# A change to a kernel

A Trainium2 kernel in Tile for eight cores. Each change is traced through the code before it is run; then its result is given, and at the end why.

## The inputs

From the reference program:

~~~python
kernel_name = 'mk_decoder_postln_d1_seqx_r8_98181a'
~~~

The reference program's inputs, by name, type and shape, before any split over the cores:

~~~text
x: bfloat16 [16, 128, 128]
ctx_1024: bfloat16 [16, 128, 128]
L0_attn_Wq: bfloat16 [128, 128]
L0_attn_bq: bfloat16 [128]
L0_attn_Wk: bfloat16 [128, 128]
L0_attn_bk: bfloat16 [128]
L0_attn_Wv: bfloat16 [128, 128]
L0_attn_bv: bfloat16 [128]
L0_attn_Wo: bfloat16 [128, 128]
L0_attn_bo: bfloat16 [128]
L0_attn_rel_k: bfloat16 [41, 8]
L0_attn_rel_v: bfloat16 [41, 8]
L0_xattn_Wq: bfloat16 [128, 128]
L0_xattn_bq: bfloat16 [128]
L0_xattn_Wk: bfloat16 [128, 128]
L0_xattn_bk: bfloat16 [128]
L0_xattn_Wv: bfloat16 [128, 128]
L0_xattn_bv: bfloat16 [128]
L0_xattn_Wo: bfloat16 [128, 128]
L0_xattn_bo: bfloat16 [128]
L0_ffn_router_w: bfloat16 [128, 8]
L0_ffn_router_b: bfloat16 [8]
L0_ffn_sw1: bfloat16 [128, 256]
L0_ffn_sb1: bfloat16 [256]
L0_ffn_sw2: bfloat16 [256, 128]
L0_ffn_sb2: bfloat16 [128]
L0_ffn_rw1: bfloat16 [8, 128, 256]
L0_ffn_rb1: bfloat16 [8, 256]
L0_ffn_rw2: bfloat16 [8, 256, 128]
L0_ffn_rb2: bfloat16 [8, 128]
~~~

## The kernel

This version passes the check below.

~~~python
import concourse.bass as bass
from concourse import mybir
BF = mybir.dt.bfloat16
F32 = mybir.dt.float32
I32 = mybir.dt.int32
ACTF = mybir.ActivationFunctionType
ALU = mybir.AluOpType
EN = mybir.EngineType
EPS = 1e-5
SCALE = 8.0 ** -0.5
ALL = [list(range(8))]
def input_shard_spec():
    s = (("core_a", "core_b", "hbm"), None, None)
    return {"x": s, "ctx_1024": s}
def V(t, p0, np_, off, dims):
    pst = t.ap[0][0]
    return bass.AP(t.tensor, t.offset + p0 * pst + off, [[pst, np_]] + [list(d) for d in dims])
def kernel(tc, ins, outs):
    nc = tc.nc
    out = outs[0][:, :, :]
    g_ = lambda k: ins[k][tuple(slice(None) for _ in ins[k].shape)]
    A = "L0_attn_"
    X = "L0_xattn_"
    FF = "L0_ffn_"
    sb = tc.alloc_tile_pool(name="sb", bufs=1)
    dr = tc.alloc_tile_pool(name="dr", bufs=1, space=bass.MemoryType.DRAM)
    psp = tc.alloc_tile_pool(name="ps", bufs=1, space=bass.MemoryType.PSUM)
    def st(shape, dt, name):
        return sb.tile(shape, dt, name=name)
    def ps(shape, dt, bank, name):
        return psp.tile(shape, dt, offset=bank * 2048, name=name)
    sy, gp, ve, sc = nc.sync, nc.gpsimd, nc.vector, nc.scalar
    AX = mybir.AxisListType.X
    def mm(o, lhsT, rhs, start, stop):
        nc.tensor.matmul(o, lhsT=lhsT, rhs=rhs, start=start, stop=stop, skip_group_check=True)
    col = lambda k: g_(k).rearrange("(n o) -> n o", o=1)
    bc = lambda k: g_(k).rearrange("(o n) -> o n", o=1).to_broadcast([128, g_(k).shape[0]])
    xt = st([128, 2, 128], BF, "xt")
    ctxt = st([128, 2, 128], BF, "ctxt")
    W = st([128, 8, 128], BF, "W")
    bcol = st([128, 4], BF, "bcol")
    bbc = st([128, 4, 128], BF, "bbc")
    relk_in = st([41, 8], BF, "relk_in")
    V2 = st([128, 128, 9], BF, "V2")
    rw_in = st([128, 8], BF, "rw_in")
    rbb_in = st([128, 8], BF, "rbb_in")
    rw = st([128, 8], BF, "rw")
    rbb = st([128, 8], BF, "rbb")
    b1p = st([128, 128], BF, "b1p")
    rb2p = st([128, 128], BF, "rb2p")
    w1 = st([128, 9, 256], BF, "w1")
    w2 = st([128, 9, 2, 128], BF, "w2")
    ones = st([128, 512], BF, "ones")
    relv = dr.tile([255, 9], BF, name="relv")
    rv = g_(A + "rel_v")
    ident = st([128, 128], BF, "ident")
    m16 = st([128, 16], F32, "m16")
    M16 = st([128, 16, 64], BF, "M16")
    m4 = st([128, 4], F32, "m4")
    mj = st([128, 4], F32, "mj")
    mb = st([128, 2], F32, "mb")
    mneg = st([128, 128], BF, "mneg")
    vx = st([128, 2, 16, 9], BF, "vx")
    vS = st([128, 2, 16, 9], BF, "vS")
    wgtP = [st([128, 128], BF, f"wgtP{u}") for u in range(2)]
    def prologue_loads():
        ve.memset(ones[:], 1.0)
        gp.memset(ident[:], 1.0)
        gp.affine_select(out=ident[:], in_=ident[:], pattern=[[-1, 128]], compare_op=ALU.is_equal,
                         fill=0.0, base=0, channel_multiplier=1)
        gp.memset(m16[:], 1.0)
        gp.affine_select(out=m16[:], in_=m16[:], pattern=[[-8, 16]], compare_op=ALU.is_ge,
                         fill=0.0, base=0, channel_multiplier=1)
        gp.affine_select(out=m16[:], in_=m16[:], pattern=[[8, 16]], compare_op=ALU.is_ge,
                         fill=0.0, base=7, channel_multiplier=-1)
        sy.dma_start(out=xt[:], in_=g_("x").rearrange("b q e -> q b e"))
        sc.dma_start(out=W[:, 0, :], in_=g_(A + "Wq"))
        sy.dma_start(out=W[:, 1, :], in_=g_(A + "Wk"))
        sc.dma_start(out=relk_in[:], in_=g_(A + "rel_k"))
        sy.dma_start(out=bcol[:, 0:1], in_=col(A + "bq"))
        sy.dma_start(out=bcol[:, 1:2], in_=col(A + "bk"))
        sy.dma_start(out=W[:, 2, :], in_=g_(A + "Wv"))
        sy.dma_start(out=W[:, 3, :], in_=g_(A + "Wo"))
        gp.dma_start(out=relv[107:148, 0:8], in_=rv)
        gp.dma_start(out=relv[0:107, 0:8], in_=rv[0:1, :].to_broadcast([107, 8]))
        gp.dma_start(out=relv[148:255, 0:8], in_=rv[40:41, :].to_broadcast([107, 8]))
        gp.dma_start(out=relv[:, 8:9].rearrange("r o -> o r"), in_=ones[0:1, 0:255])
        sy.dma_start(out=bbc[:, 0, :], in_=bc(A + "bv"))
        sy.dma_start(out=ctxt[:], in_=g_("ctx_1024").rearrange("b q e -> q b e"))
        sy.dma_start(out=W[:, 5, :], in_=g_(X + "Wk"))
        sy.dma_start(out=W[:, 6, :], in_=g_(X + "Wv"))
        sy.dma_start(out=W[:, 4, :], in_=g_(X + "Wq"))
        sy.dma_start(out=W[:, 7, :], in_=g_(X + "Wo"))
        sy.dma_start(out=V2[:].rearrange("k q d -> k (q d)"),
                     in_=bass.AP(relv.tensor, relv.offset, [[9, 128], [1, 128 * 9]]))
        ve.tensor_copy(out=M16[:], in_=V(m16, 0, 128, 0, [[1, 16], [0, 64]]))
        ve.tensor_reduce(out=m4[:], in_=m16[:].rearrange("p (a i) -> p i a", i=4), axis=AX, op=ALU.add)
        for s in range(4):
            ve.tensor_reduce(out=mj[:, s:s + 1], in_=m16[:, 4 * (3 - s):4 * (3 - s) + 4], axis=AX, op=ALU.add)
        ve.tensor_reduce(out=mb[:], in_=m16[:].rearrange("p (a b c) -> p b a c", b=2, c=2),
                         axis=mybir.AxisListType.XY, op=ALU.add)
        gp.memset(b1p[:], 0.0)
        gp.memset(rb2p[:], 0.0)
        gp.memset(mneg[:], 0.0)
        gp.affine_select(out=mneg[:], in_=mneg[:], pattern=[[1, 128]], compare_op=ALU.is_ge,
                         fill=-1e30, base=0, channel_multiplier=-1)
    def late_loads():
        gp.memset(vS[:], 1.0)
        gp.memset(vx[:], 1.0)
        for u in range(2):
            gp.memset(wgtP[u][:], 0.0)
            gp.memset(wgtP[u][:, 8:9], 1.0)
        gp.dma_start(out=bcol[:, 2:3], in_=col(X + "bq"))
        gp.dma_start(out=bcol[:, 3:4], in_=col(X + "bk"))
        gp.dma_start(out=bbc[:, 2, :], in_=bc(X + "bv"))
        gp.dma_start(out=bbc[:, 1, :], in_=bc(A + "bo"))
        gp.dma_start(out=bbc[:, 3, :], in_=bc(X + "bo"))
        sy.dma_start(out=rw_in[:], in_=g_(FF + "router_w"))
        sy.dma_start(out=rbb_in[:], in_=bc(FF + "router_b"))
        gp.tensor_scalar(out=rw[:], in0=rw_in[:], scalar1=0.5, scalar2=None, op0=ALU.mult)
        gp.tensor_scalar(out=rbb[:], in0=rbb_in[:], scalar1=0.5, scalar2=None, op0=ALU.mult)
        sy.dma_start(out=b1p[0:16, :], in_=g_(FF + "rb1").rearrange("e (c n) -> (e c) n", c=2))
        sy.dma_start(out=b1p[16:18, :], in_=g_(FF + "sb1").rearrange("(c n) -> c n", c=2))
        sy.dma_start(out=rb2p[0:8, :], in_=g_(FF + "rb2"))
        sy.dma_start(out=rb2p[8:9, :], in_=g_(FF + "sb2").rearrange("(o n) -> o n", o=1))
        sy.dma_start(out=w1[:, 8, :], in_=g_(FF + "sw1"))
        rw1 = g_(FF + "rw1").rearrange("e d h -> d e h")
        rw2 = g_(FF + "rw2").rearrange("e (c h) d -> h e c d", c=2)
        for k in range(2):
            s_ = slice(4 * k, 4 * k + 4)
            sy.dma_start(out=w1[:, s_, :], in_=rw1[:, s_, :])
        sy.dma_start(out=w2[:, 8, :, :], in_=g_(FF + "sw2").rearrange("(c h) d -> h c d", c=2))
        for e in range(8):
            sy.dma_start(out=w2[:, e, :, :], in_=rw2[:, e])
    def warm(n, bank):
        t = ps([128, 512], F32, bank, "warm")
        for _ in range(n):
            mm(t[:], ident_w[:], ones[:], True, True)
    ident_w = ones[:, 0:128]
    def idle(bank, n, m=512):
        t = ps([128, 512], F32, bank, "idle")
        for _ in range(n):
            mm(t[:, 0:m], ident_w[:], ones[:, 0:m], True, True)
    xT = st([128, 2, 128], BF, "xT")
    WT = st([128, 8, 128], BF, "WT")
    relk = st([41, 16, 8], BF, "relk")
    relp = st([128, 256], BF, "relp")
    kS = st([128, 2, 128], BF, "kS")
    qT = st([128, 2, 2, 64], BF, "qT")
    qB = st([128, 2, 16, 2, 64], BF, "qB")
    q_p = [None, None]
    def proj_self():
        xT_p = ps([128, 2, 128], BF, 0, "xT_p")
        for b in range(2):
            nc.tensor.transpose(xT_p[:, b, :], xt[:, b, :], ident[:])
        ve.tensor_copy(out=xT[:], in_=xT_p[:])
        WTa_p = ps([128, 2, 128], BF, 1, "WTa_p")
        for i in range(2):
            nc.tensor.transpose(WTa_p[:, i, :], W[:, i, :], ident[:])
            sc.copy(out=WT[:, i, :], in_=WTa_p[:, i, :])
        ve.tensor_copy(out=relk[:], in_=V(relk_in, 0, 41, 0, [[0, 16], [1, 8]]))
        for u in range(2):
            q_p[u] = ps([128, 2, 64], F32, 4 + u, f"q_p{u}")
            mm(q_p[u][:], WT[:, 0, :], xT[:, :, 64 * u:64 * u + 64], True, True)
        k_p = ps([128, 2, 128], F32, 6, "k_p")
        mm(k_p[:].rearrange("p b q -> p (b q)"), WT[:, 1, :], xT[:].rearrange("e b q -> e (b q)"), True, True)
        relp_p = ps([128, 41], F32, 2, "relp_p")
        mm(relp_p[:], relk[:].rearrange("r h d -> r (h d)"), ident[0:41, 0:41], True, True)
        sc.activation(kS[:], k_p[:], ACTF.Identity, bias=bcol[:, 1:2])
        sc.copy(out=relp[:, 107:148], in_=relp_p[:])
        gp.tensor_copy(out=relp[:, 0:107], in_=relp[:, 107:108].to_broadcast([128, 107]))
        gp.tensor_copy(out=relp[:, 148:256], in_=relp[:, 147:148].to_broadcast([128, 108]))
        for u in range(2):
            ve.tensor_scalar(out=qT[:, u], in0=q_p[u][:], scalar1=bcol[:, 0:1], scalar2=None, op0=ALU.add)
            for i in range(2):
                ve.tensor_tensor(out=V(qB, 0, 128, 2048 * u + 32 * i, [[128, 16], [64, 2], [1, 32]]),
                                 in0=V(qT, 0, 128, 128 * u + 32 * i, [[0, 16], [64, 2], [1, 32]]),
                                 in1=V(M16, 0, 128, 32 * i, [[64, 16], [0, 2], [1, 32]]), op=ALU.mult)
    def prep_v_T():
        t = ps([128, 2, 128], BF, 6, "WTv_p")
        for i in range(2):
            nc.tensor.transpose(t[:, i, :], W[:, 2 + i, :], ident[:])
        sc.copy(out=WT[:, 2:4, :], in_=t[:])
    def prep_v():
        v_p = ps([128, 2, 128], F32, 7, "v_p")
        for b in range(2):
            mm(v_p[:, b, :], xT[:, b, :], WT[:, 2, :], b == 0, True)
        ve.tensor_tensor(out=vS[:, :, :, 0:8], in0=v_p[:].rearrange("p b (h d) -> p b h d", d=8),
                         in1=V(bbc, 0, 128, 0, [[0, 2], [8, 16], [1, 8]]), op=ALU.add)
    WoR = st([128, 8, 8, 16], BF, "WoR")
    Wo2 = st([128, 8, 2, 128], BF, "Wo2")
    def prep_wo_a():
        sc.copy(out=WoR[:], in_=V(W, 0, 128, 3 * 128, [[1, 8], [0, 8], [8, 16]]))
    def prep_wo_b():
        t = ps([128, 8, 128], BF, 6, "Wo2_p")
        for d in range(8):
            nc.tensor.transpose(t[:, d, :], WoR[:, d].rearrange("p a h -> p (a h)"), ident[:])
        sc.activation(Wo2[:, :, 0, :], t[:], ACTF.Copy, scale=mb[:, 0:1])
        ve.tensor_scalar(out=Wo2[:, :, 1, :], in0=t[:], scalar1=mb[:, 1:2], scalar2=None, op0=ALU.mult)
    ctxT = st([128, 2, 128], BF, "ctxT")
    kX = st([128, 2, 128], BF, "kX")
    def prep_x_a():
        t = ps([128, 6, 128], BF, 4, "WTx_p")
        for b in range(2):
            nc.tensor.transpose(t[:, b, :], ctxt[:, b, :], ident[:])
        for i in (1, 2, 0, 3):
            nc.tensor.transpose(t[:, 2 + i, :], W[:, 4 + i, :], ident[:])
        sc.copy(out=ctxT[:], in_=t[:, 0:2])
        sc.copy(out=WT[:, 4:8, :], in_=t[:, 2:6])
    def prep_x_b():
        t2 = ps([128, 2, 2, 128], F32, 5, "kvx_p")
        mm(t2[:, 0].rearrange("p b q -> p (b q)"), WT[:, 5, :], ctxT[:].rearrange("e b q -> e (b q)"), True, True)
        mm(t2[:, 1], ident[:], V(bbc, 0, 128, 256, [[0, 2], [1, 128]]), False, False)
        for b in range(2):
            mm(t2[:, 1, b, :], ctxT[:, b, :], WT[:, 6, :], False, True)
        sc.activation(kX[:], t2[:, 0], ACTF.Identity, bias=bcol[:, 3:4])
        sc.copy(out=vx[:, :, :, 0:8], in_=t2[:, 1].rearrange("p b (h d) -> p b h d", d=8))
    class Unit:
        def __init__(s, u, sfx=""):
            s.u, s.sfx, s.b0 = u, sfx + str(u), 4 * u
            s.P = s.st([128, 64, 32], BF, "P")
        def st(s, shape, dt, name):
            return st(shape, dt, name + "_" + s.sfx)
        def ps(s, shape, dt, k, name):
            return ps(shape, dt, s.b0 + k, name + "_" + s.sfx)
        def scores(s, j):
            u = s.u
            S = s.ps([128, 16, 32], F32, j, f"S{j}")
            for b in range(2):
                mm(V(S, 0, 128, 16 * b, [[1, 16], [32, 16]]), kS[:, b, :], qB[:, u, :, b, 16 * j:16 * j + 16], b == 0, False)
            for qq in range(16):
                q = 64 * u + 16 * j + qq
                mm(S[:, qq, :], relp[:, 127 - q:255 - q], V(qB, 0, 128, 2048 * u + 16 * j + qq, [[64, 2], [128, 16]]),
                   False, qq == 15)
            sc.activation(s.P[:, 16 * j:16 * j + 16, :], S[:], ACTF.Exp, scale=SCALE)
        def rel_mm(s, k):
            if k == 0:
                s.B = [s.ps([128, 8, 4, 9], F32, i, f"B{i}") for i in range(2)]
            for g in range(8):
                mm(s.B[k][:, g], s.P[:, 32 * k + 4 * g:32 * k + 4 * g + 4, :].rearrange("k q m -> k (q m)"),
                   V(V2, 0, 128, 9 * (124 - 64 * s.u - 32 * k - 4 * g), [[1, 36]]), g == 0, True)
        def rel_norm(s):
            rB = s.st([128, 16], F32, "rB")
            s.Bn = s.st([128, 64, 8], BF, "Bn")
            rm = s.st([128, 4, 16], F32, "rm")
            for k in range(2):
                ve.reciprocal(out=rB[:, 8 * k:8 * k + 8], in_=s.B[k][:, :, 0, 8])
                yield
            ve.tensor_tensor(out=rm[:], in0=V(rB, 0, 128, 0, [[0, 4], [1, 16]]),
                             in1=V(mj, 0, 128, 0, [[1, 4], [0, 16]]), op=ALU.mult)
            yield
            for k in range(2):
                ve.tensor_tensor(out=V(s.Bn, 0, 128, 256 * k + 24, [[-8, 4], [32, 8], [1, 8]]),
                                 in0=V(s.B[k], 0, 128, 0, [[9, 4], [36, 8], [1, 8]]),
                                 in1=V(rm, 0, 128, 8 * k, [[16, 4], [1, 8], [0, 8]]), op=ALU.mult)
                yield
        def val_mm(s):
            s.O = s.ps([128, 16, 2, 9], F32, 2, "O")
            for h in range(16):
                mm(s.O[:, h], V(s.P, 0, 128, h, [[16, 128]]), vS[:, :, h, :], h == 0, h == 15)
        def norm(s, O, tag):
            rO = s.st([128, 16], F32, "rO" + tag)
            ve.reciprocal(out=rO[:], in_=O[:, :, 0, 8])
            yield
            s.On = s.st([128, 2, 16, 8], BF, "On" + tag)
            ve.tensor_tensor(out=s.On[:], in0=V(O, 0, 128, 0, [[9, 2], [18, 16], [1, 8]]),
                             in1=V(rO, 0, 128, 0, [[0, 2], [1, 16], [0, 8]]), op=ALU.mult)
            yield
        def r1_pre(s):
            u = s.u
            s.r = s.ps([128, 128], F32, 3, "r1")
            mm(s.r[:], ident[:], bbc[:, 1, :], True, False)
            for b in range(2):
                mm(s.r[64 * b:64 * b + 64], xT[:, b, 64 * u:64 * u + 64], ident[:], False, False)
        def r1_rel(s):
            for d in range(8):
                for b in range(2):
                    mm(s.r[64 * b:64 * b + 64], V(s.Bn, 0, 128, d, [[8, 64]]), Wo2[:, d, b, :], False, False)
        def onT(s, bank, tag, eng):
            t = s.ps([128, 2, 128], BF, bank, "OT_p" + tag)
            for b in range(2):
                nc.tensor.transpose(t[:, b], s.On[:, b].rearrange("p h d -> p (h d)"), ident[:])
            s.OT = s.st([128, 2, 64], BF, "OT" + tag)
            eng(out=s.OT[:], in_=V(t, 0, 128, 0, [[129, 2], [2, 64]]))
            yield
        def r_out(s, w):
            mm(s.r[:], s.OT[:].rearrange("p b q -> p (b q)"), WT[:, w, :], False, True)
        def ln(s, dst, tag):
            r = s.r
            stats = s.st([128, 6], F32, "st" + tag)
            mv = s.st([128, 2], F32, "mv" + tag)
            ve.bn_stats(out=stats[:], in_=r[:])
            yield
            ve.bn_aggr(out=mv[:], in_=stats[:])
            yield
            vv = s.st([128, 1], F32, "ve" + tag)
            w = s.st([128, 1], F32, "w" + tag)
            a = s.st([128, 1], F32, "a" + tag)
            ve.tensor_scalar(out=vv[:], in0=mv[:, 1:2], scalar1=EPS, scalar2=64.0 / 9.0, op0=ALU.add, op1=ALU.mult)
            yield
            ve.tensor_scalar(out=w[:].bitcast(I32), in0=vv[:].bitcast(I32), scalar1=-0.5, scalar2=float(0x5F3759DF),
                             op0=ALU.mult, op1=ALU.add)
            yield
            ve.scalar_tensor_tensor(out=a[:], in0=w[:], scalar=vv[:], in1=w[:], op0=ALU.mult, op1=ALU.mult)
            yield
            ve.scalar_tensor_tensor(out=a[:], in0=a[:], scalar=-10.0 / 3.0, in1=a[:], op0=ALU.add, op1=ALU.mult)
            yield
            ve.scalar_tensor_tensor(out=a[:], in0=a[:], scalar=5.0, in1=w[:], op0=ALU.add, op1=ALU.mult)
            yield
            ve.tensor_scalar(out=dst, in0=r[:], scalar1=mv[:, 0:1], scalar2=a[:], op0=ALU.subtract, op1=ALU.mult)
            yield
        def ln1(s):
            s.x1 = s.st([128, 128], BF, "x1")
            return s.ln(s.x1[:], "a")
        def x1_T(s):
            t = s.ps([128, 128], BF, 2, "x1T_p")
            nc.tensor.transpose(t[:], s.x1[:], ident[:])
            s.x1T = s.st([128, 128], BF, "x1T")
            ve.tensor_copy(out=s.x1T[:], in_=t[:])
        def xq(s):
            qp = s.ps([128, 128], F32, 2, "xq_p")
            mm(qp[:], WT[:, 4, :], s.x1T[:], True, True)
            s.qX = s.st([128, 4, 128], BF, "qX")
            ve.scalar_tensor_tensor(out=s.qX[:], in0=V(qp, 0, 128, 0, [[0, 4], [1, 128]]), scalar=bcol[:, 2:3],
                                    in1=V(m4, 0, 128, 0, [[1, 4], [0, 128]]), op0=ALU.add, op1=ALU.mult)
        def xmask(s, gs):
            if 0 in gs:
                s.XS = {}
            for g in gs:
                s.XS[g] = s.ps([128, 2, 4, 64], F32, g, f"XS{g}")
                mm(s.XS[g][:], ident[:], V(mneg, 0, 128, 64 * s.u, [[0, 8], [1, 64]]), True, False)
        def xs(s, gs):
            for g in gs:
                pr = slice(32 * g, 32 * g + 32)
                for b in range(2):
                    mm(s.XS[g][:, b], kX[pr, b, :], s.qX[pr, :, 64 * b:64 * b + 64], False, b == 1)
        def xexp(s, gs):
            if 0 in gs:
                s.PX = s.st([128, 4, 4, 64, 2], BF, "PX")
            for g in gs:
                sc.activation(V(s.PX, 0, 128, 512 * g, [[1, 2], [128, 4], [2, 64]]), s.XS[g][:], ACTF.Exp, scale=SCALE)
        def xo(s, gs):
            if 0 in gs:
                s.XO = s.ps([128, 16, 2, 9], F32, 0, "XO")
            for g in gs:
                for h in range(4 * g, 4 * g + 4):
                    mm(s.XO[:, h], s.PX[:, g, h % 4].rearrange("k q b -> k (q b)"), vx[:, :, h, :], h == 0, False)
        def r2_pre(s):
            s.r = s.ps([128, 128], F32, 2, "r2")
            mm(s.r[:], ident[:], bbc[:, 3, :], True, False)
            mm(s.r[:], ident[:], s.x1[:], False, False)
        def ln2(s):
            s.x2 = s.st([128, 128], BF, "x2")
            return s.ln(s.x2[:], "b")
        def x2_T(s):
            t = s.ps([128, 128], BF, 3, "x2T_p")
            nc.tensor.transpose(t[:], s.x2[:], ident[:])
            s.x2T = s.st([128, 128], BF, "x2T")
            ve.tensor_copy(out=s.x2T[:], in_=t[:])
        def router_mm(s):
            s.lg = s.ps([128, 8], F32, 3, "lg")
            mm(s.lg[:], s.x2T[:], rw[:], True, False)
            mm(s.lg[:], ident[:], rbb[:], False, True)
        def router(s):
            lg = s.lg
            m8 = s.st([128, 8], F32, "m8")
            ve.max(out=m8[:], in_=lg[:])
            yield
            th = s.st([128, 8], F32, "th")
            sc.activation(th[:], lg[:], ACTF.Tanh, scale=-1.0, bias=m8[:, 0:1])
            mk = s.st([128, 8], F32, "mk")
            ve.tensor_scalar(out=mk[:], in0=lg[:], scalar1=m8[:, 1:2], scalar2=None, op0=ALU.is_ge)
            yield
            om = s.st([128, 8], F32, "om")
            ve.tensor_scalar(out=om[:], in0=th[:], scalar1=-1.0, scalar2=-1.0, op0=ALU.mult, op1=ALU.add)
            yield
            ve.reciprocal(out=om[:], in_=om[:])
            yield
            ex = s.st([128, 8], F32, "ex")
            sm = s.st([128, 1], F32, "sm")
            ve.scalar_tensor_tensor(out=ex[:], in0=th[:], scalar=-1.0, in1=om[:], op0=ALU.add, op1=ALU.mult,
                                    accum_out=sm[:])
            yield
            ve.reciprocal(out=sm[:], in_=sm[:])
            yield
            ve.scalar_tensor_tensor(out=wgtP[s.u][:, 0:8], in0=ex[:], scalar=sm[:], in1=mk[:], op0=ALU.mult, op1=ALU.mult)
            yield
        def wb_mm(s):
            s.wb = s.ps([128, 8, 128], BF, 2, "wb_p")
            w = wgtP[s.u]
            for e in range(8):
                nc.tensor.transpose(s.wb[:, e, :], w[:, e:e + 1].to_broadcast([128, 128]), ident[:])
            wT_p = s.ps([128, 128], BF, 3, "wT_p")
            nc.tensor.transpose(wT_p[:], w[:], ident[:])
            s.wT = s.st([128, 128], BF, "wT")
            ve.tensor_copy(out=s.wT[:], in_=wT_p[:])
        CH = [[16, 17, 0, 1], [2, 3, 4, 5], [6, 7, 8, 9], [10, 11, 12, 13], [14, 15]]
        def h_bias(s, k):
            c = s.CH[k]
            if k == 0:
                s.h = [None] * 5
                s.G = s.st([128, 18, 128], BF, "G")
                s.Gs = s.st([128, 16, 128], BF, "Gs")
            s.h[k] = s.ps([128, 4, 128], F32, k % 2, f"h{k}")
            if k == 0:
                mm(s.h[k][:, 0:2], b1p[:], V(ident, 0, 128, 16, [[1, 2], [0, 128]]), True, False)
                mm(s.h[k][:, 2:4], b1p[:], V(ident, 0, 128, 0, [[1, 2], [0, 128]]), False, False)
            else:
                mm(s.h[k][:, 0:len(c)], b1p[:], V(ident, 0, 128, c[0], [[1, len(c)], [0, 128]]), True, False)
        def h_mm(s, k):
            c = s.CH[k]
            for i, n in enumerate(c):
                mm(s.h[k][:, i, :], w1[:, n // 2, 128 * (n % 2):128 * (n % 2) + 128], s.x2T[:], False, i == len(c) - 1)
        def gelu(s, k):
            c = s.CH[k]
            if k == 0:
                sc.activation(s.G[:, 16:18], s.h[k][:, 0:2], ACTF.Gelu)
                sc.activation(s.G[:, 0:2], s.h[k][:, 2:4], ACTF.Gelu)
            else:
                sc.activation(s.G[:, c[0]:c[0] + len(c)], s.h[k][:, 0:len(c)], ACTF.Gelu)
        def gs(s, k):
            c = s.CH[k][2:] if k == 0 else s.CH[k]
            n, e, m = c[0], c[0] // 2, len(c) // 2
            ve.tensor_tensor(out=s.Gs[:, n:n + 2 * m].rearrange("p (e c) t -> p e c t", c=2),
                             in0=s.G[:, n:n + 2 * m].rearrange("p (e c) t -> p e c t", c=2),
                             in1=V(s.wb, 0, 128, 128 * e, [[128, m], [0, 2], [1, 128]]), op=ALU.mult)
        def y_pre(s):
            s.r = s.ps([128, 128], F32, 3, "y")
            mm(s.r[:], ident[:], s.x2[:], True, False)
            mm(s.r[:], s.wT[:], rb2p[:], False, False)
        def down(s, k):
            for n in s.CH[k]:
                e, c = divmod(n, 2)
                mm(s.r[:], (s.G if e == 8 else s.Gs)[:, n, :], w2[:, e, c, :], False, n == 15)
        def ln3(s):
            return s.ln(fin[:, s.u, :], "c")
    fin = st([128, 2, 128], BF, "fin")
    def run(*gens):
        gens = list(gens)
        while gens:
            for g in list(gens):
                try:
                    next(g)
                except StopIteration:
                    gens.remove(g)
    def act_table(func):
        t = st([128, 1], F32, "tbl")
        sc.activation(t[:], m16[:, 0:1], func)
    cp_a = lambda out, in_: sc.copy(out=out, in_=in_)
    cp_v = lambda out, in_: ve.tensor_copy(out=out, in_=in_)
    with tc.manual_schedule(engines={EN.PE, EN.Activation, EN.DVE, EN.Pool}):
        prologue_loads()
        warm(7, 7)
        proj_self()
        late_loads()
        prep_v_T()
        prep_wo_a()
        a, c = Unit(0), Unit(1)
        a.scores(0)
        a.scores(1)
        prep_v()
        a.scores(2)
        a.scores(3)
        prep_wo_b()
        c.scores(0)
        c.scores(1)
        a.rel_mm(0)
        a.rel_mm(1)
        a.val_mm()
        run(a.rel_norm())
        prep_x_a()
        c.scores(2)
        a.r1_pre()
        a.r1_rel()
        prep_x_b()
        run(a.norm(a.O, "a"))
        c.scores(3)
        run(a.onT(0, "a", cp_v))
        idle(1, 1)
        c.rel_mm(0)
        a.r_out(3)
        c.rel_mm(1)
        c.val_mm()
        c.r1_pre()
        run(a.ln1(), c.rel_norm())
        run(c.norm(c.O, "a"))
        a.xmask([0, 1])
        c.r1_rel()
        a.x1_T()
        a.xmask([3])
        a.xq()
        run(c.onT(0, "a", cp_a))
        idle(5, 1)
        c.r_out(3)
        a.xs([0, 1, 3])
        a.xmask([2])
        a.xs([2])
        a.xexp([0, 1, 3, 2])
        run(c.ln1())
        c.xmask([0, 1])
        idle(6, 2)
        c.x1_T()
        c.xmask([3])
        c.xq()
        a.xo([0, 1, 3])
        c.xs([0, 1, 3])
        c.xmask([2])
        c.xs([2])
        a.xo([2])
        a.r2_pre()
        run(a.norm(a.XO, "b"))
        c.xexp([0, 1, 3, 2])
        act_table(ACTF.Gelu)
        run(a.onT(1, "b", cp_v))
        idle(3, 1)
        a.r_out(7)
        c.xo([0])
        idle(3, 1)
        c.xo([1])
        idle(3, 1)
        c.xo([3])
        idle(3, 1)
        c.xo([2])
        run(a.ln2())
        c.r2_pre()
        run(c.norm(c.XO, "b"))
        a.x2_T()
        a.h_bias(0)
        a.router_mm()
        a.h_mm(0)
        run(c.onT(1, "b", cp_v))
        a.h_bias(1)
        c.r_out(7)
        a.h_mm(1)
        run(c.ln2(), a.router())
        a.gelu(0)
        a.gelu(1)
        c.h_bias(0)
        c.h_bias(1)
        a.wb_mm()
        c.x2_T()
        c.router_mm()
        c.h_mm(0)
        a.y_pre()
        a.h_bias(2)
        a.h_mm(2)
        a.gelu(2)
        c.h_mm(1)
        run(c.router())
        a.gs(0)
        a.down(0)
        a.gs(1)
        a.down(1)
        a.h_bias(3)
        a.h_mm(3)
        a.gelu(3)
        c.gelu(0)
        c.gelu(1)
        a.h_bias(4)
        a.h_mm(4)
        a.gelu(4)
        c.wb_mm()
        c.y_pre()
        a.gs(2)
        a.down(2)
        c.gs(0)
        c.down(0)
        a.gs(3)
        a.down(3)
        c.gs(1)
        c.h_bias(2)
        c.h_mm(2)
        c.gelu(2)
        a.gs(4)
        a.down(4)
        c.down(1)
        c.h_bias(3)
        c.h_mm(3)
        c.gelu(3)
        def tail():
            for k in range(2, 5):
                if k == 2:
                    c.h_bias(4)
                    c.h_mm(4)
                    c.gelu(4)
                c.gs(k)
                c.down(k)
                yield
                yield
        run(a.ln3(), tail())
        run(c.ln3())
    every = st([128, 8, 2, 128], BF, "every")
    with tc.collective(replica_groups=ALL, shared_outs=[every[:]], sems=1) as cc:
        (recv,) = cc.sems
        cc.remote_dma_broadcast_einops(every[:].rearrange("p r u d -> p r (u d)"), fin[:].rearrange("p u d -> p (u d)"),
                                       remote_sem=recv, repeat="R p f -> S p R f")
        cc.wait_inc(recv, 16, acquire=[every[:]])
    for b in range(2):
        for u in range(2):
            eng = nc.sync if (b + u) % 2 == 0 else nc.scalar
            eng.dma_start(out=out.rearrange("(r b) (u q) d -> b u q r d", b=2, u=2)[b, u],
                          in_=every[64 * b:64 * b + 64, :, u, :])
    psp.release()
    dr.release()
    sb.release()
~~~

## The check

Each version is built for the chip and then run in the instruction-level simulator with its race detector on. The run must end, and the outputs must be finite and agree with the reference within bounds. A version can fail by a data race, a semaphore race, a deadlock, NaN or inf, wrong values, a read of memory that it has not written, or a refusal by the build. The simulator fills memory that was never written with NaN and refuses most reads of bytes that still belong to an earlier tile. Tile gives a tile its slot at its first write; tiles of one tag take their slots in the order in which the code first writes them, while other ready work may be reordered; a deadlock over slots is found when the kernel is built.

## Change 1, to the kernel above

~~~diff
--- before.py
+++ after.py
@@ -468,125 +468,111 @@
         a.rel_mm(1)
         a.val_mm()
         run(a.rel_norm())
+        c.scores(2)
+        c.scores(3)
         prep_x_a()
-        c.scores(2)
         a.r1_pre()
         a.r1_rel()
         prep_x_b()
         run(a.norm(a.O, "a"))
-        c.scores(3)
+        c.rel_mm(0)
         run(a.onT(0, "a", cp_v))
-        idle(1, 1)
-        c.rel_mm(0)
+        c.rel_mm(1)
         a.r_out(3)
-        c.rel_mm(1)
         c.val_mm()
-        c.r1_pre()
         run(a.ln1(), c.rel_norm())
         run(c.norm(c.O, "a"))
-        a.xmask([0, 1])
+        c.r1_pre()
+        a.xmask([0])
         c.r1_rel()
         a.x1_T()
-        a.xmask([3])
+        run(c.onT(0, "a", cp_v))
         a.xq()
-        run(c.onT(0, "a", cp_a))
-        idle(5, 1)
         c.r_out(3)
+        a.xmask([1, 3])
+        run(c.ln1())
         a.xs([0, 1, 3])
         a.xmask([2])
         a.xs([2])
         a.xexp([0, 1, 3, 2])
-        run(c.ln1())
+        c.x1_T()
         c.xmask([0, 1])
-        idle(6, 2)
-        c.x1_T()
+        c.xq()
         c.xmask([3])
-        c.xq()
         a.xo([0, 1, 3])
         c.xs([0, 1, 3])
+        a.xo([2])
         c.xmask([2])
         c.xs([2])
-        a.xo([2])
+        c.xexp([0, 1, 3, 2])
+        act_table(ACTF.Gelu)
         a.r2_pre()
         run(a.norm(a.XO, "b"))
-        c.xexp([0, 1, 3, 2])
-        act_table(ACTF.Gelu)
         run(a.onT(1, "b", cp_v))
-        idle(3, 1)
         a.r_out(7)
-        c.xo([0])
-        idle(3, 1)
-        c.xo([1])
-        idle(3, 1)
-        c.xo([3])
-        idle(3, 1)
-        c.xo([2])
         run(a.ln2())
+        a.h_bias(0)
+        c.xo([0, 1])
+        a.h_bias(1)
+        c.xo([3, 2])
         c.r2_pre()
         run(c.norm(c.XO, "b"))
         a.x2_T()
-        a.h_bias(0)
         a.router_mm()
         a.h_mm(0)
+        a.gelu(0)
         run(c.onT(1, "b", cp_v))
-        a.h_bias(1)
+        a.h_mm(1)
+        a.gelu(1)
         c.r_out(7)
-        a.h_mm(1)
-        run(c.ln2(), a.router())
-        a.gelu(0)
-        a.gelu(1)
+        a.h_bias(2)
+        a.h_mm(2)
+        a.gelu(2)
         c.h_bias(0)
         c.h_bias(1)
+        run(c.ln2(), a.router())
+        a.h_bias(3)
+        a.h_mm(3)
+        a.gelu(3)
         a.wb_mm()
         c.x2_T()
         c.router_mm()
         c.h_mm(0)
-        a.y_pre()
-        a.h_bias(2)
-        a.h_mm(2)
-        a.gelu(2)
         c.h_mm(1)
-        run(c.router())
-        a.gs(0)
-        a.down(0)
-        a.gs(1)
-        a.down(1)
-        a.h_bias(3)
-        a.h_mm(3)
-        a.gelu(3)
-        c.gelu(0)
-        c.gelu(1)
         a.h_bias(4)
         a.h_mm(4)
         a.gelu(4)
-        c.wb_mm()
-        c.y_pre()
-        a.gs(2)
-        a.down(2)
-        c.gs(0)
-        c.down(0)
-        a.gs(3)
-        a.down(3)
-        c.gs(1)
+        a.y_pre()
+        def a_gs():
+            for k in range(5):
+                a.gs(k)
+                yield
+        run(c.router(), a_gs())
+        a.down(0)
+        c.gelu(0)
+        a.down(1)
+        c.gelu(1)
         c.h_bias(2)
         c.h_mm(2)
         c.gelu(2)
-        a.gs(4)
-        a.down(4)
-        c.down(1)
+        a.down(2)
+        c.wb_mm()
+        c.y_pre()
         c.h_bias(3)
         c.h_mm(3)
         c.gelu(3)
+        a.down(3)
+        a.down(4)
+        c.h_bias(4)
+        c.h_mm(4)
+        c.gelu(4)
         def tail():
-            for k in range(2, 5):
-                if k == 2:
-                    c.h_bias(4)
-                    c.h_mm(4)
-                    c.gelu(4)
+            for k in range(5):
                 c.gs(k)
                 c.down(k)
                 yield
-                yield
+                if k < 3:
+                    yield
         run(a.ln3(), tail())
         run(c.ln3())
     every = st([128, 8, 2, 128], BF, "every")
~~~

### Trace

1. The diff, hunk by hunk.
   - `c.scores(2)`, `c.scores(3)` move ahead of `prep_x_a()`: banks 6, 7, then 4.
   - `c.rel_mm(0)` and `c.rel_mm(1)` move around `a.onT`: banks 4, 5, 0. `idle(1, 1)` goes.
   - `c.r1_pre()` moves behind `c.norm`: bank 7.
   - `a.xmask` is split into `[0]`, `[1, 3]`, `[2]`: banks 0; 1, 3; 2. `c.onT` takes `cp_v` in place of `cp_a` and moves before `a.xq()`. `c.ln1` moves before `a.xs`.
   - Attention tail: `c.x1_T`, `c.xq`, `c.xmask`, `c.xexp`, `act_table` and `a.r2_pre` are reordered; the `idle` calls on banks 3, 5, 6 go.
   - `a.h_bias(0)` moves ahead of the `c.xo` calls and `a.h_bias(1)` between them: banks 0, 1, 4.
   - The FFN: a's `h_bias/h_mm/gelu` run earlier, all of `a.gs` moves into `a_gs()` interleaved with `c.router()`, and all of c's `gs/down` go into `tail()`.
   - No shape, tile name or offset changes.

2. Rule for the banks. `psp.tile(..., offset=bank * 2048)` pins each tile, and `manual_schedule` keeps PE, ACT, DVE and Pool in written order. A bank is reused safely if every access of the old tile is written before the first write of the next. Unit a has banks 0 to 3, and c has 4 to 7 (`s.b0 = 4 * u`). Each bank is walked below in the new order.

3. Bank 0: `xT_p`, S0, B0, `OT_pa`, XS0, XO, h0, h2, h4. B0's last read is in `a.rel_norm()`, before `a.onT(0, ...)`. `OT_pa` is copied by `cp_v` before `a.xmask([0])`. XS0 is read by `a.xexp` before `a.xo([0, 1, 3])`. XO is last read in `run(a.norm(a.XO, "b"))`, ahead of `a.h_bias(0)`. `a.gelu(0)` precedes `a.h_bias(2)`, and `a.gelu(2)` precedes `a.h_bias(4)`. The chain holds.

4. Bank 1: `WTa_p`, S1, B1, XS1, `OT_pb`, h1, h3. B1 is read in `rel_norm`. XS1 is masked in `a.xmask([1, 3])` and exponentiated before `a.onT(1, ...)`. Its copy precedes `a.h_bias(1)`, and `a.gelu(1)` precedes `a.h_bias(3)`. Does the split mask lose XS0? `if 0 in gs: s.XS = {}` resets only in the `[0]` call, so the dictionary keeps key 0.

5. Bank 2: `relp_p`, S2, O, `x1T_p`, `xq_p`, XS2, r2, `wb_p`. O is read in `a.norm(a.O, "a")` before `a.x1_T()`. The `qX` read of `xq_p` sits inside `a.xq()`, before `a.xmask([2])`. XS2 is read by `a.xexp` before `a.r2_pre()`, and r2 by `a.ln2()` before `a.wb_mm()`. Bank 3: S3, r1, XS3, `x2T_p`, lg, `wT_p`, y. `a.ln1()` finishes with r1 long before `a.xmask([1, 3])`, and `a.router()` finishes with lg before `a.wb_mm()` writes `wT_p`. `a.y_pre()` follows its copy.

6. Bank 4: `q_p0`, S0, `WTx_p`, B0, `OT_pa`, XS0, XO, h0, h2, h4 of c. `prep_x_a()` ends with two `sc.copy` reads before `c.rel_mm(0)`. B0 is read in `run(a.ln1(), c.rel_norm())`, before `c.onT(0, ...)`; that copy precedes `c.xmask([0, 1])`. `c.xexp` precedes `c.xo([0, 1])`, `c.norm(c.XO, "b")` precedes `c.h_bias(0)`, and `c.gelu(0)` and `c.gelu(2)` precede `c.h_bias(2)` and `c.h_bias(4)`. No overlap appears.

7. Bank 5: `q_p1`, S1, `kvx_p`, B1, XS1, `OT_pb`, h1, h3 of c. `kvx_p` is read at the end of `prep_x_b()`. `s.B` makes both B tiles at `k == 0`, but B1 is first written in `c.rel_mm(1)`, which is after those reads in any case. `c.gelu(1)` precedes `c.h_bias(3)`.

8. Bank 6: `Wo2_p` is read in `prep_wo_b()`, before the moved `c.scores(2)`. Then O, whose `c.norm` precedes `c.x1_T()`; `xq_p` before `c.xmask([2])`; XS2's exp before `c.r2_pre()`; `c.ln2()` before `c.wb_mm()`. Bank 7: `v_p` is read in `prep_v()` before `c.scores(3)`; S3's exp is before `c.r1_pre()`; `c.ln1()` is before `c.xmask([3])`; XS3's exp is before `c.x2_T()`; `c.router()` is before `c.wb_mm()`; `c.y_pre()` comes last. Both are clean.

9. Moved reads: does each value have its writer earlier? `c.rel_mm(1)` needs `P[:, 32:64]`, written by the exps of `c.scores(2)` and `(3)`. `c.r1_rel()` needs `s.r` from `c.r1_pre()` and `Bn` from `c.rel_norm()`; both precede it. `c.x1_T()` follows `c.ln1()`, which follows `c.r_out(3)`. `a.h_mm(0)` follows `a.x2_T()`; `a.h_bias(0)` reads only `b1p` and `ident`, and creates `G` and `Gs`. `c.h_mm(0)` follows `c.x2_T()`, which follows `c.ln2()`. All are defined in time.

10. Is the `has_written` state disturbed? By the Trainium skill's PSUM page, a first matmul clears the bits of its whole bank in the quadrants written. Each open group owns its bank: y of a in 3, h2 to h4 in 0 and 1, y of c in 7. `c.xo([0, 1])` then `c.xo([3, 2])` has a start only at `h == 0`, and the columns of later heads are clear, so they overwrite; with g = 0 first, the order of the other g is immaterial. `a.h_bias(1)` in between writes bank 1, while c's XO is in bank 4. Removed `idle` calls wrote scratch tiles that nothing read.

11. Interleaving `run(c.router(), a_gs())`. Trip one: `ve.max` of c, then `a.gs(0)`. Trip two: c's Tanh on ACT and `mk` on DVE, then `a.gs(1)`. Trip five: `ex` with `accum_out=sm`, then `a.gs(4)`. `a.gs(4)` reads `G[:, 14:16]`, written by `a.gelu(4)`, which stands ahead of that Tanh on ACT. `a.wb_mm()` has written `wb`. Could another DVE operation between `ex` and the reciprocal of `sm` spoil the sum? `sm` is an SBUF tile written out by that instruction itself, so nothing is held in the engine. Closed.

12. `tail()`: k = 0 to 4 performs `c.gs(k)` and `c.down(k)` once each; the yields number 2, 2, 2, 1, 1. `run` drains both generators whatever their lengths. All five `c.gelu` calls precede it. `c.down(4)` ends with n = 15 and stop, then `c.ln3` reads y. For a, `a.down(0)` to `a.down(4)` all precede `a.ln3()`, and `r = s.r` is taken at the first `next`, when it is y.

13. Could queues block in a cycle? Every wait found points to an instruction written earlier, and PE, ACT, DVE and Pool follow written order, so that order itself satisfies the waits among them. `cp_v` for `c.onT` is a VectorE read of bf16 PSUM into SBUF, and the PSUM page allows reads of any dtype. No SBUF space is added.

14. Weighing. No fault was found. The riskiest new access is the earlier reuse of bank 0 by `a.h_bias(0)` and of bank 4 by `c.rel_mm(0)`; they close on `run(a.norm(a.XO, "b"))` and on `sc.copy(out=WT[:, 4:8, :], in_=t[:, 2:6])`. What remains is builder behaviour that the lines do not show. The forecast is a pass.

Verdict before the run: it passes the check (chance of passing: 94 in 100).

### Result

The version passed the check.

## Why change 1 passed

A near version read memory that it had not written, or went out of bounds:

~~~text
concourse.bass_interp.WorkerFailure: Worker process crashed during simulation: 1 (exit code 1), 2 (exit code 1), 3 (exit code 1), 4 (exit code 1), 5 (exit code 1), 6 (exit code 1), 7 (exit code 1), 8 (exit code 1)
Worker 1 raised RuntimeError: Attempt to read data for sbuf tensor WT_131 (id: 34) accessed memory that's uninitialized
(The other workers' errors are in this exception's `raised`, and on stderr.)
~~~

From that version to this one:

~~~diff
--- before.py
+++ after.py
@@ -471,6 +471,8 @@
         c.scores(2)
         c.scores(3)
+        prep_x_a()
         a.r1_pre()
         a.r1_rel()
+        prep_x_b()
         run(a.norm(a.O, "a"))
         c.rel_mm(0)
@@ -489,6 +491,4 @@
         c.r_out(3)
         a.xmask([1, 3])
-        prep_x_a()
-        prep_x_b()
         run(c.ln1())
         a.xs([0, 1, 3])
~~~

The order that could most easily break is that of `WT[:, 4, :]`. `a.xq()` reads it in `mm(qp[:], WT[:, 4, :], s.x1T[:], True, True)`, and its only writer is `sc.copy(out=WT[:, 4:8, :], in_=t[:, 2:6])` inside `prep_x_a()`. Here `prep_x_a()` stands behind the moved `c.scores(2)` and `c.scores(3)`, yet still ahead of `a.r1_pre()`, and so well ahead of `a.xq()`.

The near version had `prep_x_a()` and `prep_x_b()` after `a.xmask([1, 3])`, behind `a.xq()`. Its message names the tile: `sbuf tensor WT_131`, `uninitialized`. The message does not name the instruction, but every other read of `WT` written ahead of `prep_x_a()` in that version takes slots 0 to 3, which `proj_self()` and `prep_v_T()` had filled, so it is the read of slot 4 in `a.xq()`. The rule comes from the check: a version can fail by a read of memory that it has not written.

The bank reuse holds too. `prep_x_a()` reads bank 4 out before `c.rel_mm(0)` writes it, and `prep_x_b()` reads bank 5 out before `c.rel_mm(1)`. `run(a.norm(a.XO, "b"))` reads bank 0 before `a.h_bias(0)`. With the compute engines in written order, each of these waits looks back to an earlier line.

The trace in hindsight. Steps 3 to 8 decide the PSUM side: each bank's last read is written before its next tile, and the passing run agrees. Step 9 asks whether each moved read has an earlier writer, but its list leaves out `a.xq()` and its operand `WT[:, 4, :]`, the place where the near version broke. Step 14 quotes the right `sc.copy` line, but as the read that frees bank 4, not as the write that fills `WT`. The result settles the `a_gs()` interleave of step 11 and the early `a.h_bias` calls for the simulator; a chip run is not run.

To carry over. When whole helper calls are reordered under a manual schedule, list for each one the SBUF slices it writes as well as its PSUM bank, and check that every reader of those slices, here `WT[:, 4, :]` in `xq`, still comes later in the code.
